# A change to a kernel

A Trainium2 kernel in raw Bass. Each change is traced through the code before it is run; then its result is given, and at the end why.

## The inputs

From the reference program:

~~~python
kernel_name = 'mk_adaln_ffn_d1_seqx_r8_5de5d0'
~~~

The reference program's inputs, by name, type and shape:

~~~text
x: float32 [32, 32, 256]
cond_2048: float32 [32, 256]
L0_cond_ada_w: float32 [256, 1536]
L0_cond_ada_b: float32 [1536]
L0_cond_qkv_w: float32 [256, 6144]
L0_cond_qkv_b: float32 [6144]
L0_cond_out_w: float32 [2048, 256]
L0_cond_out_b: float32 [256]
L0_cond_ffn_w1: float32 [256, 1024]
L0_cond_ffn_b1: float32 [1024]
L0_cond_ffn_w2: float32 [1024, 256]
L0_cond_ffn_b2: float32 [256]
L0_ffn_w1: float32 [1024, 256]
L0_ffn_g1: float32 [256]
L0_ffn_w2: float32 [1024, 256]
L0_ffn_g2: float32 [256]
L0_ffn_w3: float32 [256, 1024]
L0_ffn_g3: float32 [1024]
~~~

## The kernel

This version passes the check below. Parts that the changes do not touch are left out, as marked.

~~~python
from contextlib import ExitStack
import concourse.bass as bass
from concourse import mybir
F32 = mybir.dt.float32
F32R = mybir.dt.float32r
BF16 = mybir.dt.bfloat16
ALU = mybir.AluOpType
ACT = mybir.ActivationFunctionType
AX = mybir.AxisListType
P = 128
LN_EPS = 1e-6
RMS_EPS = 1e-8
# ... lines 13 to 24 left out
def adaln_bitffn(nc, x, cond, ada_w, ada_b, qkv_w, qkv_b, out_w, out_b, ffn_w1, ffn_b1, ffn_w2, ffn_b2,
                 w1, g1, w2, g2, w3, g3, out):
    NB, TB, D = x.shape
# ... lines 28 to 32 left out
    H = INNER // DH
    HG = 4
    NG = H // HG
    GC = HG * DH
    MLP = ffn_w1.shape[1]
    MT = MLP // P
# ... lines 39 to 60 left out
    with ExitStack() as ctx:
# ... lines 62 to 69 left out
        NBIAS = 6 * KD + 3 * H + MT
# ... lines 71 to 89 left out
        f2_hi = sb("f2_hi", [P, MT, D], F32R)
        f2_lo = sb("f2_lo", [P, MT, D], F32R)
# ... lines 92 to 110 left out
        w3t = sb("w3t", [P, MT, D], BF16)
# ... lines 112 to 122 left out
        h_hi = sb("h_hi", [P, MT, QT], F32R)
        h_lo = sb("h_lo", [P, MT, QT], F32R)
# ... lines 125 to 143 left out
        hf = work[:, 0:MT * QT].rearrange("p (m t) -> p m t", m=MT)
# ... lines 145 to 154 left out
        hqt_bf = bf_work[:, 2 * D:4 * D].bitcast(BF16).rearrange("p (m t) -> p m t", m=MT)
        hsq_dump = work[:, TW + MLP:TW + MLP + 2 * D].bitcast(BF16)
        late_h = w_stage[:, 0:2 * MLP].rearrange("p (i c) -> p i c", i=2)
        late_xa = w_stage[:, 2 * MLP:2 * MLP + 2 * D].rearrange("p (i d) -> p i d", i=2)
        late_dump = w_stage[:, 2 * MLP + 2 * D:2 * MLP + 4 * D].bitcast(BF16)
        late_rows = wo_stage[:, :, :].rearrange("p h d -> p (h d)")
        late_hq = late_rows[:, 0:2 * D].bitcast(BF16)
        late_hqt = late_rows[:, 2 * D:4 * D].bitcast(BF16).rearrange("p (m t) -> p m t", m=MT)
# ... lines 163 to 181 left out
        late_z_banks = ((wide_bank, proj_bank), (wide_bank, proj_bank))
# ... lines 183 to 297 left out
        def _(sp):
# ... lines 299 to 307 left out
            def load_next_qk(u, hg):
                for c in range(HALVES):
                    sp.wait_ge(qk_hi, HALVES * u + c + 1)
                    sp.wait_ge(qk_lo, HALVES * u + c + 1)
                    load_qk((hg + 1) % NG, c)
            def load_next_v(u, hg):
                sp.wait_ge(vw_hi, u + 1)
                sp.wait_ge(vw_lo, u + 1)
                load_v((hg + 1) % NG)
            def load_wo(hg):
                sp.dma_start(wo_stage[:, :, :], wo_d[:, hg * HG:(hg + 1) * HG, :]).then_inc(wo_in, 16)
            def load_next_wo(u, hg):
                sp.wait_ge(wo_hi_made, u + 1)
                sp.wait_ge(wo_lo_made, u + 1)
                load_wo((hg + 1) % NG)
# ... lines 323 to 370 left out
            sp.dma_start(f2_stage.rearrange("p (m c) -> p m c", m=MT), ffn2_d).then_inc(f2_in, 16)
# ... lines 372 to 383 left out
            with sp.Fori(0, NQ - 2) as g:
                Q = g + 1
                for hg in range(NG):
                    load_next_qk(NG * Q + hg, hg)
                    if hg == 1:
                        next_gate1(Q)
                    load_next_v(NG * Q + hg, hg)
                    load_next_wo(NG * Q + hg - 1, (hg - 1) % NG)
# ... lines 392 to 395 left out
            for hg in range(NG):
                if hg < NG - 1:
                    load_next_qk(NG * Q + hg, hg)
                if hg == 1:
                    next_gate1(Q)
                if hg < NG - 1:
                    load_next_v(NG * Q + hg, hg)
                load_next_wo(NG * Q + hg - 1, (hg - 1) % NG)
# ... lines 404 to 409 left out
        def _(pe):
# ... lines 411 to 418 left out
            def qk_unit(u, h, first=False):
# ... lines 420 to 425 left out
                elif not first:
# ... lines 427 to 463 left out
            def out_proj(u, t, hg):
# ... lines 465 to 469 left out
                three_pass(out_bank[:, t * D:(t + 1) * D],
                           [(at_hi[:, t, h, :], at_lo[:, t, h, :], wo_hi[:, h, :], wo_lo[:, h, :])
                            for h in range(HG)], start=(hg == 0 and t == 0),
                           stop=(hg == NG - 1 and t == 1)).then_inc(out_mm, 1)
# ... lines 474 to 512 left out
            def tern_turn(p):
# ... lines 514 to 518 left out
                for b in range(2):
                    dst = (wide_bank[0], turn_bank)[b][:, :].bitcast(BF16)
                    for m in range(MT):
# ... lines 522 to 527 left out
            for hg in range(NG):
# ... lines 529 to 553 left out
                elif hg == 1:
                    tern_totals()
                elif hg == 3:
# ... lines 557 to 564 left out
            def ffn1(b, banks=wide_bank):
                pe.wait_ge(f1_lo_made, KD)
                pe.wait_ge(x2_hi_made, b + 1)
                pe.wait_ge(x2_lo_made, b + 1)
                for m in range(MT):
                    pair = m // 2
                    if m % 2 == 0 and pair >= 2:
                        pe.wait_ge(gelu_done, MT * b + 2 * (pair - 1))
                    cols = slice(m * P, (m + 1) * P)
                    mm = three_pass(banks[pair % 2][:, (m % 2) * QT:(m % 2 + 1) * QT],
                                    [(f1_hi[:, k, cols], f1_lo[:, k, cols], x2_hi[:, k, :], x2_lo[:, k, :])
                                     for k in range(KD)])
                    if m % 2 == 1:
                        mm.then_inc(ffn1_mm, 1)
            def ffn2(b, t):
                pe.wait_ge(h_hi_made, (MT // 2) * (b + 1))
                pe.wait_ge(h_lo_made, (MT // 2) * (b + 1))
                pe.wait_ge(f2_lo_made, 2)
                pe.wait_ge(x2_scaled, b + 1)
                tok = slice(t * P, (t + 1) * P)
                three_pass(ffn2_bank[t][:, 0:D],
                           [(h_hi[:, m, tok], h_lo[:, m, tok], f2_hi[:, m, :], f2_lo[:, m, :])
                            for m in range(MT)]).then_inc(ffn2_mm, 1)
            def end_ffn2(b):
                last = MT // 2 - 1
                for j in range(MT // 2):
                    pe.wait_ge(h_hi_made, (MT // 2) * b + j + 1)
                    pe.wait_ge(h_lo_made, (MT // 2) * b + j + 1)
# ... lines 593 to 600 left out
            def q_turn(b, t):
                pe.wait_ge(q_ready, 2 * b + t + 1)
                pe.wait_ge(ffn2_read, 2 * b + 2)
                if t == 1:
                    pe.wait_ge(q_kept, 2 * b + 1)
                dst = turn_bank[:, t * D:(t + 1) * D].bitcast(BF16)
                for i in range(2):
                    for k in range(KD):
                        mm = pe.transpose(dst[:, (i * KD + k) * P:(i * KD + k + 1) * P],
                                          q_bf[:, t, i, k * P:(k + 1) * P], ident_bf[:, :])
                mm.then_inc(q_turned, 1)
            def z_product(b, t, c, banks=wide_bank, read=None):
                if c == 0:
                    pe.wait_ge(q_kept, 2 * b + t + 1)
                if read is not None:
                    pe.wait_ge(h_ready, 4 * b + read)
                for i in range(2):
                    for k in range(KD):
                        mm = pe.matmul(banks[i][:, :], qt_bf[:, t, i * KD + k, :], w12t[:, i, k, c * MC:(c + 1) * MC],
                                       start=(k == 0), stop=(k == KD - 1))
                mm.then_inc(z_mm, 1)
            def hq_turn(b, t, dst=turn_bank, rows=hq_bf):
# ... lines 623 to 627 left out
                for m in range(MT):
# ... lines 629 to 631 left out
            def last_product(b, t, dst, rows=hqt_bf):
                pe.wait_ge(hq_kept, 2 * b + t + 1)
                for m in range(MT):
                    mm = pe.matmul(dst[:, 0:D], rows[:, m, :], w3t[:, m, :], start=(m == 0), stop=(m == MT - 1))
                mm.then_inc(last_mm, 1)
            with pe.Fori(0, NQ - 2) as g:
                u = NG * (g + 1)
                x1_wait(g + 1)
                for h in range(HG):
                    qk_unit(u, h)
                v_unit(u, 0)
                for t in range(2):
                    attend(u - 1, t)
                v_unit(u, 1)
                for t in range(2):
                    out_proj(u - 1, t, NG - 1)
                for t in range(2):
                    score(u, t)
                for h in range(HG - 1):
                    qk_unit(u + 1, h)
                x2_turn(g)
                qk_unit(u + 1, HG - 1)
                v_unit(u + 1, 0)
                for t in range(2):
                    attend(u, t)
                v_unit(u + 1, 1)
                ffn1(g)
                pe.wait_ge(out_read, 2 * (g + 1))
                for t in range(2):
                    out_proj(u, t, 0)
                for t in range(2):
                    score(u + 1, t)
                for t in range(2):
                    ffn2(g, t)
                for h in range(HG):
                    qk_unit(u + 2, h)
                v_unit(u + 2, 0)
                for t in range(2):
                    attend(u + 1, t)
                v_unit(u + 2, 1)
                q_turn(g, 0)
                z_product(g, 0, 0)
                out_proj(u + 1, 0, 1)
                z_product(g, 0, 1, read=1)
                out_proj(u + 1, 1, 1)
                q_turn(g, 1)
                z_product(g, 1, 0, read=2)
                for t in range(2):
                    score(u + 2, t)
                z_product(g, 1, 1, read=3)
                for h in range(HG):
                    qk_unit(u + 3, h)
                for t in range(2):
                    v_unit(u + 3, t)
                hq_turn(g, 0)
                for t in range(2):
                    attend(u + 2, t)
                pe.wait_ge(h_ready, 4 * g + 4)
                last_product(g, 0, wide_bank[0])
                for t in range(2):
                    out_proj(u + 2, t, 2)
                hq_turn(g, 1)
                for t in range(2):
                    score(u + 3, t)
                last_product(g, 1, wide_bank[1])
            a, b = NQ - 2, NQ - 1
            for hg in range(NG):
                u = NG * b + hg
                if hg == 0:
                    x1_wait(b)
                for h in range(HG):
                    qk_unit(u, h)
                    if hg == 1 and h == HG - 2:
                        x2_turn(a)
                v_unit(u, 0)
                for t in range(2):
# ... lines 708 to 732 stand in the diff
                pe.wait_ge(h_ready, 4 * a + 3)
                last_product(a, t, wide_bank[t], late_hqt)
            pe.wait_ge(hq_kept, 2 * b)
            for t in range(2):
                q_turn(b, t)
                for c in range(2):
                    if t + c == 0:
                        pe.wait_ge(h_ready, 4 * b)
                    elif t == 1 and c == 0:
                        pe.wait_ge(out_ready, 2 * b)
                    z_product(b, t, c, end_z_banks[t][c], read=1 if t + c == 2 else None)
            for t in range(2):
                hq_turn(b, t, end_hq_bank[t])
                last_product(b, t, end_last_bank[t])
        @block.vector
        def _(dve):
            own = Count(startup_steps)
            def after(n):
                dve.wait_ge(startup_steps, n)
            dve.wait_ge(ident_made, 2)
            dve.tensor_copy(ident_bf[:, :], ident[:, :]).then_inc(ident_bf_made, 1)
            def x_stats(i):
                dve.wait_ge(x_in[i], 16)
                for t in (2 * i, 2 * i + 1):
                    n = own.up(dve.bn_stats(bn[:, t, :], xin[:, t, :]))
                for t in (2 * i, 2 * i + 1):
                    after(n)
                    n = own.up(dve.bn_aggr(mv[:, t, :], bn[:, t, :]))
                after(n)
                dve.tensor_scalar(var_eps[:, 2 * i:2 * i + 2], mv[:, 2 * i:2 * i + 2, 1], LN_EPS, None,
                                  ALU.add).then_inc(var_ready, 1)
            def x_norm(i):
                dve.wait_ge(rstd_ready, i + 1)
                if i >= 2:
                    dve.wait_ge(x_turned, i - 1)
                for t in (2 * i, 2 * i + 1):
                    dve.tensor_scalar(xn[:, t % 4, :], xin[:, t, :], mv[:, t, 0:1], rstd[:, t:t + 1], ALU.subtract,
                                      ALU.mult).then_inc(xn_ready, 1)
            def x1_scale(i):
                def cols(j):
                    return ada_t[:, j:j + KD, i * QB:(i + 1) * QB].unsqueeze(3).broadcast_to([P, KD, QB, TB])
                dve.wait_ge(x_turned, i + 1)
                place = (i - 1) % NQ
                d4 = x1[:, :, place * QT:(place + 1) * QT].rearrange("p k (b t) -> p k b t", b=QB)
                s4 = (turn_bank, wide_bank[0])[i % 2][:, :].rearrange("p (k b t) -> p k b t", k=KD, b=QB)
                n = own.up(dve.tensor_tensor(d4, s4, cols(KD), ALU.mult))
                after(n)
                dve.tensor_tensor(d4, d4, cols(0), ALU.add).then_inc(x1_ready, 1)
            def x1_split(Q, place):
                src = x1[:, :, bass.ds(place * QT, QT)]
                dve.tensor_copy(x1_hi[:, :, :], src).then_inc(x1_hi_made, 1)
                dve.wait_ge(x1_hi_made, Q + 1)
                dve.tensor_tensor(x1_lo[:, :, :], src, x1_hi[:, :, :].bitcast(F32), ALU.subtract).then_inc(x1_lo_made, 1)
            def ada_columns(i, src):
                dve.wait_ge(ada_mm, i + 1)
                dst = ada_t[:, 2 * KD * i:2 * KD * (i + 1), :]
                first = 3 * KD * i
                n = own.up(dve.tensor_tensor(
                    dst, src[:, 0:2 * KD * NB].rearrange("p (j b) -> p j b", j=2 * KD),
                    bias_cols[:, first:first + 2 * KD].unsqueeze(2).broadcast_to([P, 2 * KD, NB]), ALU.add))
                after(n)
                dve.tensor_scalar(dst[:, KD:, :], dst[:, KD:, :], 1.0, None, ALU.add).then_inc(ada_made, 1)
            def split_qk(u, c, first=False):
                s = slice(c * CH, (c + 1) * CH)
                dve.wait_ge(qkw_in[c], 32 * (u + 1))
                if not first:
                    dve.wait_ge(projected, NPROJ * (u - 1) + 2 * (c + 1))
                dve.tensor_copy(w_hi[:, s], w_stage[:, s]).then_inc(qk_hi, 1)
# ... lines 801 to 832 left out
            def keep_v(u, hg, t, first=False):
                dve.wait_ge(projected, NPROJ * u + HG + t + 1)
                if not first:
                    dve.wait_ge(attended, 2 * u - 1 + t)
                dve.tensor_tensor(v_sb[:, t, :], proj_bank[t][:, :], bv_row[:, hg * GC:(hg + 1) * GC],
                                  ALU.add).then_inc(v_kept, 1)
# ... lines 839 to 890 left out
            for t in range(2):
                keep_v(0, 0, t, first=True)
# ... lines 893 to 906 left out
            for t in range(2):
                keep_v(1, 1, t)
# ... lines 909 to 918 left out
            for t in range(2):
                keep_v(2, 2, t)
# ... lines 921 to 930 left out
            for t in range(2):
                keep_v(3, 3, t)
            dve.wait_ge(projected, NPROJ * NG)
# ... lines 934 to 939 left out
            def residual(b, steps, xa=xa):
                dve.wait_ge(gate1_in, 16 * BPT * (b + 1))
                dve.wait_ge(out_mm, 2 * NG * (b + 1))
# ... lines 943 to 975 left out
            def h_high(b, j):
                dve.wait_ge(gelu_done, MT * b + 2 * j + 2)
                dve.tensor_copy(h_hi[:, 2 * j:2 * j + 2, :], hf[:, 2 * j:2 * j + 2, :]).then_inc(h_hi_made, 1)
            def ffn_residual(b, t, rows=None, xa=xa):
                src = ffn2_bank[t][:, 0:D] if rows is None else rows
                if t == 0:
                    dve.wait_ge(gate2_in, 16 * BPT * (b + 1))
                dve.wait_ge(ffn2_mm, 2 * b + (t + 1 if rows is None else 2))
                dve.tensor_tensor(ffn_tmp, src, b2_row[:, :], ALU.add).then_inc(ffn2_read, 1)
                dve.wait_ge(ffn2_read, 2 * b + t + 1)
                dve.tensor_tensor(ffn_tmp, ffn_tmp, gate2[:, t, :], ALU.mult).then_inc(gate2_read, 1)
                dve.wait_ge(gate2_read, 2 * b + t + 1)
                dve.tensor_tensor(xa[:, t, :], xa[:, t, :], ffn_tmp, ALU.add).then_inc(xc_ready, 1)
                dve.wait_ge(xc_ready, 2 * b + t + 1)
            def quantise_max(b, t, steps, xa=xa):
                xc = xa[:, t, :]
                n = steps.up(dve.tensor_tensor(xg[:, t], xc.unsqueeze(1).broadcast_to([P, 2, D]), g12_row[:, :, :],
                                               ALU.mult))
                ffn_after(n)
                maxima = steps.up(dve.tensor_reduce(amax[:, t, :], xg[:, t], AX.X, ALU.max, apply_absolute_value=True))
                dve.wait_ge(sq_ready, 2 * b + t + 1)
                dve.tensor_scalar(mean_sq[:, t:t + 1], sq_sum[:, t:t + 1], 1.0 / D, RMS_EPS, ALU.mult,
                                  ALU.add).then_inc(ms_ready, 1)
                return maxima
            def quantise_round(b, t, steps, maxima):
                dve.wait_ge(rms_ready, 2 * b + t + 1)
                ffn_after(maxima)
                n = steps.up(dve.tensor_scalar(qmax[:, t, :], amax[:, t, :], rms[:, t:t + 1], QUANT_FLOOR, ALU.mult,
                                               ALU.max))
                ffn_after(n)
                n = steps.up(dve.reciprocal(qrec[:, t, :], qmax[:, t, :]))
                ffn_after(n)
                n = steps.up(dve.tensor_scalar(qscale[:, t, :], qrec[:, t, :], rms[:, t:t + 1], 127.0, ALU.mult,
                                               ALU.mult))
                dve.wait_ge(ln_done, 1)
                steps.up(dve.scalar_tensor_tensor(deq[:, t, :], qmax[:, t, :], 0.5 / 127.0, alpha[:, 0:2], ALU.mult,
                                                  ALU.mult))
                ffn_after(n)
                for i in range(2):
                    dve.tensor_scalar(xg[:, t, i, :], xg[:, t, i, :], qscale[:, t, i:i + 1], ROUND, ALU.mult,
                                      ALU.add).then_inc(q_rounded, 1)
            def hidden(b, t, c, banks=wide_bank, h_sb=h_sb):
                cols = slice(c * MC, (c + 1) * MC)
                dve.wait_ge(silu_done, 4 * b + 2 * t + c + 1)
                dve.scalar_tensor_tensor(h_sb[:, t, cols], banks[1][:, :], deq[:, t, 1:2], swish[:, cols],
                                         ALU.mult, ALU.mult).then_inc(h_ready, 1)
            def hidden_max(b, t, steps, h_sb=h_sb):
                h = h_sb[:, t, :]
                dve.wait_ge(h_ready, 4 * b + 2 * t + 2)
                dve.wait_ge(hsq_ready, 2 * b + t + 1)
                dve.tensor_scalar(hmean_sq[:, t:t + 1], hsq_sum[:, t:t + 1], 1.0 / MLP, RMS_EPS, ALU.mult,
                                  ALU.add).then_inc(hms_ready, 1)
                dve.wait_ge(g3_in, 16)
                n = steps.up(dve.tensor_tensor(h, h, g3_row[:, :], ALU.mult))
                ffn_after(n)
                return steps.up(dve.tensor_reduce(hamax[:, t:t + 1], h, AX.X, ALU.max, apply_absolute_value=True))
            def hidden_round(b, t, steps, maximum, h_sb=h_sb):
                h = h_sb[:, t, :]
                dve.wait_ge(hrms_ready, 2 * b + t + 1)
                ffn_after(maximum)
                n = steps.up(dve.tensor_scalar(hqmax[:, t:t + 1], hamax[:, t:t + 1], hrms[:, t:t + 1], QUANT_FLOOR,
                                               ALU.mult, ALU.max))
                ffn_after(n)
                n = steps.up(dve.reciprocal(hqrec[:, t:t + 1], hqmax[:, t:t + 1]))
                ffn_after(n)
                n = steps.up(dve.tensor_scalar(hqscale[:, t:t + 1], hqrec[:, t:t + 1], hrms[:, t:t + 1], 127.0,
                                               ALU.mult, ALU.mult))
                steps.up(dve.tensor_scalar(hdeq[:, t:t + 1], hqmax[:, t:t + 1], 0.5 / 127.0, alpha[:, 2:3], ALU.mult,
                                           ALU.mult))
                ffn_after(n)
                dve.tensor_scalar(h, h, hqscale[:, t:t + 1], ROUND, ALU.mult, ALU.add).then_inc(hq_rounded, 1)
# ... lines 1047 to 1051 left out
            with dve.Fori(0, NQ - 2) as g:
                u = NG * (g + 1)
# ... lines 1054 to 1064 left out
                for t in range(2):
                    keep_v(u, 0, t)
# ... lines 1067 to 1081 left out
                keep_v(u + 1, 1, 0)
                for j in range(MT // 2):
                    h_high(g, j)
                keep_v(u + 1, 1, 1)
                split_v(u + 2)
                split_wo(u + 1)
                for t in range(2):
                    softmax_shift(u + 1, t)
                for t in range(2):
                    ffn_residual(g, t)
                    softmax_norm(u + 1, t)
                maxima = [quantise_max(g, t, steps) for t in range(2)]
                for t in range(2):
                    quantise_round(g, t, steps, maxima[t])
                for t in range(2):
                    at_low(u + 1, t)
                for c in range(HALVES):
                    split_qk(u + 3, c)
                keep_v(u + 2, 2, 0)
                hidden(g, 0, 0)
                keep_v(u + 2, 2, 1)
                hidden(g, 0, 1)
                split_wo(u + 2)
                hidden(g, 1, 0)
                softmax_shift(u + 2, 0)
                split_v(u + 3)
                softmax_shift(u + 2, 1)
                hidden(g, 1, 1)
                hidden_round(g, 0, steps, hidden_max(g, 0, steps))
                for t in range(2):
                    softmax_norm(u + 2, t)
                maximum = hidden_max(g, 1, steps)
                for t in range(2):
                    at_low(u + 2, t)
                hidden_round(g, 1, steps, maximum)
                split_qk(u + 4, 0)
                split_qk(u + 4, 1)
                for t in range(2):
                    keep_v(u + 3, 3, t)
                dve.wait_ge(projected, NPROJ * (u + NG))
                x1_split(g + 2, g + 1)
                for t in range(2):
                    output(g, t, wide_bank[t])
            assert steps.n == FFN_STEPS, steps.n
            a, b = NQ - 2, NQ - 1
            u = NG * b
            steps = Count(ffn_steps, FFN_STEPS * a)
            for t in range(2):
                softmax_shift(u - 1, t)
            split_v(u)
            split_wo(u - 1)
            for t in range(2):
                softmax_norm(u - 1, t)
            for c in range(HALVES):
                split_qk(u + 1, c)
            for t in range(2):
                at_low(u - 1, t)
            for t in range(2):
                keep_v(u, 0, t)
            split_v(u + 1)
            residual(a, steps)
            for t in range(2):
                softmax_shift(u, t)
            for t in range(2):
                x2_norm(a, t)
            split_wo(u)
            for t in range(2):
                softmax_norm(u, t)
            x2_scale(a)
            x2_low(a)
            for c in range(HALVES):
# ... lines 1153 to 1160 stand in the diff
                softmax_shift(u + 1, t)
            for t in range(2):
                softmax_norm(u + 1, t)
            for c in range(HALVES):
                split_qk(u + 3, c)
            for t in range(2):
                at_low(u + 1, t)
            for t in range(2):
                keep_v(u + 2, 2, t)
# ... lines 1170 to 1218 stand in the diff
            for c in range(2):
                hidden(b, 0, c, end_z_banks[0][c])
            maximum = hidden_max(b, 0, steps)
            hidden(b, 1, 0, end_z_banks[1][0])
            hidden_round(b, 0, steps, maximum)
            hidden(b, 1, 1, end_z_banks[1][1])
            hidden_round(b, 1, steps, hidden_max(b, 1, steps))
            for t in range(2):
                output(b, t, end_last_bank[t])
        @block.scalar
        def _(act):
            def keep_qk(u, hg, h):
                act.wait_ge(projected, NPROJ * u + h + 1)
                for s, dst in enumerate((q_t, k_t)):
                    c = QKVB + s * H + hg * HG + h
                    act.activation(dst[:, h, :], proj_bank[h % 2][:, s * QT:(s + 1) * QT], ACT.Identity,
                                   bias=bias_cols[:, c:c + 1]).then_inc(qk_kept, 1)
            def gather(u, t):
                act.wait_ge(scored, 2 * u + t + 1)
                src = att_bank[t][:, :].rearrange("p (h c) -> p h c", h=HG)
                for j in range(BPT):
                    r = slice(j * TB, (j + 1) * TB)
                    act.copy(scores[r, t, :, :], src[r, :, r]).then_inc(gathered, 1)
            def exponent(u, t):
                act.wait_ge(shifted, 2 * u + t + 1)
                act.activation(scores[:, t, :, :], scores[:, t, :, :], ACT.Exp, scale=SM_SCALE).then_inc(exp_done, 1)
            def at_high(u, t):
                act.wait_ge(attended, 2 * u + t + 1)
                act.copy(at_hi[:, t, :, :], att_bank[t][:, :].rearrange("p (h c) -> p h c", h=HG)).then_inc(at_hi_made, 1)
            def keep_and_exponent(u, hg):
                keep_qk(u, hg, 0)
                exponent(u - 1, 0)
                keep_qk(u, hg, 1)
                exponent(u - 1, 1)
                keep_qk(u, hg, 2)
                keep_qk(u, hg, 3)
            def tern_abs(p):
                i = TERN_ORDER[p]
                act.wait_ge(tern_in[i], 16)
                if p >= 1:
                    act.wait_ge(abs_ready, p)
                act.activation(abs_dump, tern_stage[i], ACT.Abs, accum_out=abs_sum[:, i:i + 1]).then_inc(abs_ready, 1)
            act.wait_ge(cols_made, 2)
            for h in range(HG):
                keep_qk(0, 0, h)
            tern_abs(0)
            for t in range(2):
                gather(0, t)
            def tern_keep(p):
                i = TERN_ORDER[p]
                for b in range(2):
                    act.wait_ge(tern_turned, 2 * p + b + 1)
                    src = (wide_bank[0], turn_bank)[b][:, :].bitcast(BF16)
                    if i < 2:
                        ins = act.copy(w12t[:, i, b, :], src)
                    else:
                        ins = act.copy(w3t[:, :, b * P:(b + 1) * P], src.rearrange("p (m c) -> p m c", m=MT))
                    ins.then_inc(tern_kept, 1)
            def high_f1(k):
                act.wait_ge(f1_in[k], 16)
                act.copy(f1_hi[:, k, :], f1_stage[k]).then_inc(f1_hi_made, 1)
            keep_and_exponent(1, 1)
            for t in range(2):
                at_high(0, t)
            tern_abs(1)
            tern_abs(2)
            for t in range(2):
                gather(1, t)
# ... lines 1287 to 1299 left out
            for j in range(2):
                m = slice(j * MT // 2, (j + 1) * MT // 2)
                act.copy(f2_hi[:, m, :], f2_stage.rearrange("p (m c) -> p m c", m=MT)[:, m, :]).then_inc(f2_hi_made, 1)
# ... lines 1303 to 1310 left out
            def gelu(b, banks=wide_bank):
                act.wait_ge(f2_lo_made, 2)
                for m in range(MT):
                    act.wait_ge(ffn1_mm, (MT // 2) * b + m // 2 + 1)
                    act.activation(hf[:, m, :], banks[m // 2 % 2][:, (m % 2) * QT:(m % 2 + 1) * QT], ACT.Gelu,
                                   bias=bias_cols[:, B1 + m:B1 + m + 1]).then_inc(gelu_done, 1)
            def square(b, t, xa=xa):
                act.wait_ge(xc_ready, 2 * b + t + 1)
                if t == 1:
                    act.wait_ge(sq_ready, 2 * b + 1)
                act.activation(sq_dump, xa[:, t, :], ACT.Square, accum_out=sq_sum[:, t:t + 1]).then_inc(sq_ready, 1)
            def convert(b, t):
                act.wait_ge(q_rounded, 2 * (2 * b + t + 1))
                act.activation(q_bf[:, t], xg[:, t], ACT.Copy, bias=-ROUND).then_inc(q_ready, 1)
            def keep_q(b, t):
                act.wait_ge(q_turned, 2 * b + t + 1)
                act.copy(qt_bf[:, t, :, :], turn_bank[:, t * D:(t + 1) * D].bitcast(BF16).rearrange(
                    "p (j t) -> p j t", j=2 * KD)).then_inc(q_kept, 1)
            def silu(b, t, c, banks=wide_bank):
                act.wait_ge(z_mm, 4 * b + 2 * t + c + 1)
                if t == 1:
                    act.wait_ge(h_ready, 4 * b + c + 1)
                act.activation(swish[:, c * MC:(c + 1) * MC], banks[0][:, :], ACT.Silu,
                               scale=deq[:, t, 0:1]).then_inc(silu_done, 1)
            def square_hidden(b, t, h_sb=h_sb, dump=hsq_dump):
                act.wait_ge(h_ready, 4 * b + 2 * t + 2)
                act.wait_ge(q_ready, 2 * b + 2)
                if t == 1:
                    act.wait_ge(hsq_ready, 2 * b + 1)
                act.activation(dump, h_sb[:, t, :], ACT.Square, accum_out=hsq_sum[:, t:t + 1]).then_inc(hsq_ready, 1)
            def convert_hidden(b, t, h_sb=h_sb, rows=hq_bf):
                act.wait_ge(hq_rounded, 2 * b + t + 1)
                if t == 1:
                    act.wait_ge(hq_turned, 2 * b + 1)
                act.activation(rows, h_sb[:, t, :], ACT.Copy, bias=-ROUND).then_inc(hq_ready, 1)
            def keep_hq(b, t, src=turn_bank, dst=hqt_bf):
                act.wait_ge(hq_turned, 2 * b + t + 1)
                if t == 1:
                    act.wait_ge(last_mm, 2 * b + 1)
                act.copy(dst, src[:, :].bitcast(BF16).rearrange("p (m t) -> p m t", m=MT)).then_inc(hq_kept, 1)
            with act.Fori(0, NQ - 2) as g:
                u = NG * (g + 1)
                keep_and_exponent(u, 0)
                for t in range(2):
                    at_high(u - 1, t)
                for t in range(2):
                    gather(u, t)
                keep_qk(u + 1, 1, 0)
                keep_qk(u + 1, 1, 1)
                for t in range(2):
                    exponent(u, t)
                keep_qk(u + 1, 1, 2)
                keep_qk(u + 1, 1, 3)
                x2_high(g)
                for t in range(2):
                    at_high(u, t)
                gelu(g)
                for t in range(2):
                    gather(u + 1, t)
                for t in range(2):
                    exponent(u + 1, t)
                for t in range(2):
                    square(g, t)
                    keep_qk(u + 2, 2, t)
                keep_qk(u + 2, 2, 2)
                keep_qk(u + 2, 2, 3)
                convert(g, 0)
                for t in range(2):
                    at_high(u + 1, t)
                keep_q(g, 0)
                convert(g, 1)
                silu(g, 0, 0)
                silu(g, 0, 1)
                keep_q(g, 1)
                square_hidden(g, 0)
                silu(g, 1, 0)
                for t in range(2):
                    gather(u + 2, t)
                silu(g, 1, 1)
                for t in range(2):
                    exponent(u + 2, t)
                for h in range(HG):
                    keep_qk(u + 3, 3, h)
                square_hidden(g, 1)
                convert_hidden(g, 0)
                keep_hq(g, 0)
                for t in range(2):
                    at_high(u + 2, t)
                convert_hidden(g, 1)
                keep_hq(g, 1)
                for t in range(2):
                    gather(u + 3, t)
            a, b = NQ - 2, NQ - 1
            for hg in range(NG):
                u = NG * b + hg
                keep_and_exponent(u, hg)
                if hg == 1:
# ... lines 1408 to 1432 stand in the diff
            convert_hidden(a, 0, late_h, late_hq)
            keep_hq(a, 0, dst=late_hqt)
            for t in range(2):
                convert(b, t)
            convert_hidden(a, 1, late_h, late_hq)
            keep_hq(a, 1, dst=late_hqt)
            keep_q(b, 0)
            for c in range(2):
                silu(b, 0, c, end_z_banks[0][c])
            keep_q(b, 1)
            square_hidden(b, 0)
            for c in range(2):
                silu(b, 1, c, end_z_banks[1][c])
            square_hidden(b, 1)
            for t in range(2):
                convert_hidden(b, t)
                keep_hq(b, t, end_hq_bank[t])
        @block.gpsimd
        def _(pool):
            pool.memset(ident[:, :], 0.0).then_inc(ident_made, 1)
            pool.wait_ge(ident_made, 1)
            pool.affine_select(out=ident[:, :], in_=ident[:, :], compare_op=ALU.not_equal, fill=1.0, base=0,
                               pattern=[[-1, P]], channel_multiplier=1).then_inc(ident_made, 1)
            pool.memset(minus_half[:, :], -0.5).then_inc(const_made, 1)
            pool.memset(ones[:, :], 1.0).then_inc(const_made, 1)
            pool.memset(probs_t[:, :, :, :].rearrange("p a b c -> p (a b c)"), 0.0).then_inc(probs_zeroed, 1)
            pool.wait_ge(const_made, 2)
            def inv_sqrt(dst, src, made):
                pool.tensor_tensor(dst, src, minus_half[:, 0:src.shape[1]], ALU.pow).then_inc(made, 1)
            def x_rstd(i):
                pool.wait_ge(var_ready, i + 1)
                inv_sqrt(rstd[:, 2 * i:2 * i + 2], var_eps[:, 2 * i:2 * i + 2], rstd_ready)
            def low_half(u, c):
                s = slice(c * CH, (c + 1) * CH)
                pool.wait_ge(qk_hi, HALVES * u + c + 1)
                pool.tensor_tensor(w_lo[:, s], w_stage[:, s], w_hi[:, s].bitcast(F32), ALU.subtract).then_inc(qk_lo, 1)
            def low_qk(u):
                for c in range(HALVES):
                    low_half(u, c)
            def low_v(u):
                pool.wait_ge(vw_hi, u + 1)
                pool.tensor_tensor(w_lo[:, SLOT:], w_stage[:, SLOT:], w_hi[:, SLOT:].bitcast(F32),
                                   ALU.subtract).then_inc(vw_lo, 1)
            def low_wo(u):
                pool.wait_ge(wo_hi_made, u + 1)
                pool.tensor_tensor(wo_lo[:, :, :], wo_stage[:, :, :], wo_hi[:, :, :].bitcast(F32),
                                   ALU.subtract).then_inc(wo_lo_made, 1)
            def low_f1(k):
                pool.wait_ge(f1_hi_made, k + 1)
                pool.tensor_tensor(f1_lo[:, k, :], f1_stage[k], f1_hi[:, k, :].bitcast(F32),
                                   ALU.subtract).then_inc(f1_lo_made, 1)
            x_rstd(0)
            low_qk(0)
            x_rstd(1)
            low_v(0)
            low_qk(1)
            low_v(1)
            low_wo(0)
            x_rstd(2)
            x_rstd(3)
            for u in range(1, NG):
                low_qk(u + 1)
                if u + 1 < NG:
                    low_v(u + 1)
                    low_wo(u)
                if u >= 2:
                    low_f1(u - 2)
            for j in range(2):
                m = slice(j * MT // 2, (j + 1) * MT // 2)
                pool.wait_ge(f2_hi_made, j + 1)
                pool.tensor_tensor(f2_lo[:, m, :], f2_stage.rearrange("p (m c) -> p m c", m=MT)[:, m, :],
                                   f2_hi[:, m, :].bitcast(F32), ALU.subtract).then_inc(f2_lo_made, 1)
            def x2_rstd(b):
                for t in range(2):
                    pool.wait_ge(var2_ready, 2 * b + t + 1)
                    inv_sqrt(rstd[:, t:t + 1], var_eps[:, t:t + 1], rstd2_ready)
            def h_low(b):
                for j in range(MT // 2):
                    m = slice(2 * j, 2 * j + 2)
                    pool.wait_ge(h_hi_made, (MT // 2) * b + j + 1)
                    pool.tensor_tensor(h_lo[:, m, :], hf[:, m, :], h_hi[:, m, :].bitcast(F32),
                                       ALU.subtract).then_inc(h_lo_made, 1)
            def rms_of(b, t):
                pool.wait_ge(ms_ready, 2 * b + t + 1)
                inv_sqrt(rms[:, t:t + 1], mean_sq[:, t:t + 1], rms_ready)
            def hidden_rms(b, t):
                pool.wait_ge(hms_ready, 2 * b + t + 1)
                inv_sqrt(hrms[:, t:t + 1], hmean_sq[:, t:t + 1], hrms_ready)
            with pool.Fori(0, NQ - 2) as g:
                u = NG * (g + 1)
                low_v(u)
                low_wo(u - 1)
                low_qk(u + 1)
                low_v(u + 1)
                x2_rstd(g)
                low_wo(u)
                low_qk(u + 2)
                h_low(g)
                low_v(u + 2)
                low_wo(u + 1)
                for t in range(2):
                    rms_of(g, t)
                low_qk(u + 3)
                low_wo(u + 2)
                hidden_rms(g, 0)
                low_v(u + 3)
                hidden_rms(g, 1)
                low_half(u + 4, 0)
                low_half(u + 4, 1)
# ... lines 1542 to 1562 stand in the diff
        "L0_cond_out_b", "L0_cond_ffn_w1", "L0_cond_ffn_b1", "L0_cond_ffn_w2", "L0_cond_ffn_b2", "L0_ffn_w1",
        "L0_ffn_g1", "L0_ffn_w2", "L0_ffn_g2", "L0_ffn_w3", "L0_ffn_g3"]
_OUT = ((32, 32, 256), "float32")
def kernel(**inputs):
    import numpy as np
    import concourse.bacc as bacc
    from concourse.bass_utils import run_bass_kernel_spmd
    nc = bacc.Bacc("TRN2", target_bir_lowering=False, num_devices=1)
    arrays, args = {}, []
    for name in _INS:
        a = np.ascontiguousarray(inputs[name])
        arrays[f"in_{name}"] = a
        args.append(nc.dram_tensor(f"in_{name}", a.shape, mybir.dt.from_np(a.dtype), kind="ExternalInput").ap())
    shape, dtype = _OUT
    args.append(nc.dram_tensor("out_0", shape, mybir.dt.from_np(np.dtype(dtype)), kind="ExternalOutput").ap())
    adaln_bitffn(nc, *args)
    r = run_bass_kernel_spmd(nc, [arrays], core_ids=[0])
    return r.results[0]["out_0"]
~~~

## The check

Each version is built for the chip and then run in the instruction-level simulator with its race detector on. The run must end, and the outputs must be finite and agree with the reference within bounds. A version can fail by a data race, a semaphore race, a deadlock, NaN or inf, wrong values, a read of memory that it has not written, or a refusal by the build. The simulator fills memory that was never written with NaN and refuses most reads of bytes that still belong to an earlier tile.

## Change 1, to the kernel above

~~~diff
--- before.py
+++ after.py
@@ -708,25 +708,27 @@
                     attend(u - 1, t)
                 v_unit(u, 1)
                 if hg == 1:
+                    ffn1(a)
                     pe.wait_ge(out_read, 2 * b)
-                if hg == NG - 1:
-                    ffn1(a)
+                elif hg == 2:
+                    for t in range(2):
+                        ffn2(a, t)
                 for t in range(2):
                     out_proj(u - 1, t, (hg - 1) % NG)
                 for t in range(2):
                     score(u, t)
-            for t in range(2):
-                ffn2(a, t)
+            q_turn(a, 0)
+            for c in range(2):
+                z_product(a, 0, c, late_z_banks[0][c])
+            q_turn(a, 1)
             for t in range(2):
                 attend(u, t)
             for t in range(2):
                 out_proj(u, t, NG - 1)
+            for c in range(2):
+                z_product(a, 1, c, late_z_banks[1][c], read=c + 1)
             x2_turn(b, att_bank[0])
             ffn1(b, end_ffn1_bank)
-            for t in range(2):
-                q_turn(a, t)
-                for c in range(2):
-                    z_product(a, t, c, late_z_banks[t][c], read=c + 1 if t == 1 else None)
             end_ffn2(b)
             for t in range(2):
                 hq_turn(a, t, rows=late_hq)
@@ -1153,8 +1155,10 @@
                 split_qk(u + 2, c)
             for t in range(2):
                 at_low(u, t)
-            for t in range(2):
-                keep_v(u + 1, 1, t)
+            keep_v(u + 1, 1, 0)
+            for j in range(MT // 2):
+                h_high(a, j)
+            keep_v(u + 1, 1, 1)
             split_v(u + 2)
             split_wo(u + 1)
             for t in range(2):
@@ -1170,49 +1174,46 @@
             split_v(u + 3)
             split_wo(u + 2)
             for t in range(2):
+                ffn_residual(a, t)
+            for t in range(2):
                 softmax_shift(u + 2, t)
             for t in range(2):
                 softmax_norm(u + 2, t)
+            maxima = [quantise_max(a, t, steps) for t in range(2)]
             for t in range(2):
                 at_low(u + 2, t)
             for t in range(2):
+                quantise_round(a, t, steps, maxima[t])
+            for t in range(2):
                 keep_v(u + 3, 3, t)
-            for j in range(MT // 2):
-                h_high(a, j)
             u = u + 3
             for t in range(2):
                 softmax_shift(u, t)
             split_wo(u)
             for t in range(2):
                 softmax_norm(u, t)
+            hidden(a, 0, 0, late_z_banks[0][0], late_h)
             for t in range(2):
                 at_low(u, t)
-            ffn_residual(a, 0)
-            ffn_residual(a, 1)
+            hidden(a, 0, 1, late_z_banks[0][1], late_h)
             residual(b, steps, late_xa)
-            maxima = [quantise_max(a, 0, steps), None]
             for t in range(2):
                 x2_norm(b, t, late_xa)
-            maxima[1] = quantise_max(a, 1, steps)
             x2_scale(b, att_bank[0])
             x2_low(b)
-            for t in range(2):
-                quantise_round(a, t, steps, maxima[t])
+            for c in range(2):
+                hidden(a, 1, c, late_z_banks[1][c], late_h)
             for j in range(MT // 2):
                 m = slice(2 * j, 2 * j + 2)
                 h_high(b, j)
                 dve.wait_ge(h_hi_made, (MT // 2) * b + j + 1)
                 dve.tensor_tensor(h_lo[:, m, :], hf[:, m, :], h_hi[:, m, :].bitcast(F32), ALU.subtract).then_inc(h_lo_made, 1)
-            for t in range(2):
-                for c in range(2):
-                    hidden(a, t, c, late_z_banks[t][c], late_h)
+            hidden_round(a, 0, steps, hidden_max(a, 0, steps, late_h), late_h)
             for t in range(2):
                 ffn_residual(b, t, out_bank[:, t * D:(t + 1) * D], late_xa)
             maxima = [quantise_max(b, t, steps, late_xa) for t in range(2)]
-            maximum = hidden_max(a, 0, steps, late_h)
             for t in range(2):
                 quantise_round(b, t, steps, maxima[t])
-            hidden_round(a, 0, steps, maximum, late_h)
             hidden_round(a, 1, steps, hidden_max(a, 1, steps, late_h), late_h)
             for t in range(2):
                 output(a, t, wide_bank[t])
@@ -1408,25 +1409,28 @@
                     x2_high(a)
                 for t in range(2):
                     at_high(u - 1, t)
-                if hg == NG - 1:
+                if hg == 1:
                     gelu(a)
                 for t in range(2):
                     gather(u, t)
+                if hg == 2:
+                    for t in range(2):
+                        square(a, t)
+            for t in range(2):
+                convert(a, t)
             for t in range(2):
                 exponent(u, t)
+            keep_q(a, 0)
+            silu(a, 0, 0, late_z_banks[0][0])
+            silu(a, 0, 1, late_z_banks[0][1])
+            keep_q(a, 1)
             for t in range(2):
                 at_high(u, t)
-            for t in range(2):
-                square(a, t)
+            square_hidden(a, 0, late_h, late_dump)
+            for c in range(2):
+                silu(a, 1, c, late_z_banks[1][c])
             x2_high(b)
-            for t in range(2):
-                convert(a, t)
             gelu(b, end_ffn1_bank)
-            for t in range(2):
-                keep_q(a, t)
-                for c in range(2):
-                    silu(a, t, c, late_z_banks[t][c])
-            square_hidden(a, 0, late_h, late_dump)
             square_hidden(a, 1, late_h, late_dump)
             for t in range(2):
                 square(b, t, late_xa)
@@ -1542,21 +1546,22 @@
             a, b = NQ - 2, NQ - 1
             for hg in range(NG):
                 u = NG * b + hg
+                if hg == 2:
+                    h_low(a)
                 low_v(u)
                 low_wo(u - 1)
                 if hg < NG - 1:
                     low_qk(u + 1)
                 if hg == 0:
                     x2_rstd(a)
-            h_low(a)
+            for t in range(2):
+                rms_of(a, t)
             low_wo(u)
             x2_rstd(b)
-            for t in range(2):
-                rms_of(a, t)
+            hidden_rms(a, 0)
             for t in range(2):
                 rms_of(b, t)
-            for t in range(2):
-                hidden_rms(a, t)
+            hidden_rms(a, 1)
             for t in range(2):
                 hidden_rms(b, t)
 _INS = ["x", "cond_2048", "L0_cond_ada_w", "L0_cond_ada_b", "L0_cond_qkv_w", "L0_cond_qkv_b", "L0_cond_out_w",
~~~

### Trace

1. Hunks in order.
 - PE: `ffn1(a)` moves from hg 3 to hg 1 and `ffn2(a,t)` to hg 2. `q_turn(a,0)`, `z_product(a,0,c)` and `q_turn(a,1)` go ahead of the last `attend`. `z_product(a,1,c)` goes after the last `out_proj`, before `x2_turn(b)` and `ffn1(b)`. Touched: wide_bank, proj_bank, turn_bank.
 - DVE 1153: `h_high(a,j)` goes between the two `keep_v(u+1,1,·)`.
 - DVE 1170: `ffn_residual(a)`, `quantise_max(a)` and `quantise_round(a)` precede `keep_v(u+3,3,t)`; `hidden(a,·,·)` is spread around `at_low` and `residual(b)`; `hidden_round(a,0)` moves ahead of `ffn_residual(b)`.
 - ACT: `gelu(a)` at hg 1, `square(a)` at hg 2, then `convert`, `exponent`, `keep_q`, `silu` and `square_hidden(a,0)` before `x2_high(b)` and `gelu(b)`.
 - Pool: `h_low(a)` at hg 2; `rms_of(a)` before the last `low_wo`; `hidden_rms(a,0)` before `rms_of(b)`.
 Below, U = NG*b, with units U to U+3.

2. Does `ffn1(a)` at hg 1 meet an earlier reader of wide_bank? The previous block leaves `last_product(g,t,wide_bank[t])` there, read by `output(g,t,wide_bank[t])` on DVE. `ffn1` waits for `x2_lo_made, b + 1`, and DVE issues `x2_low(a)` after those outputs. DVE is strict FIFO by the Trainium skill's VectorE queue statement. The steady loop runs the same sequence: v_unit(u+1,1), ffn1(g), the out_read wait, out_proj. No new overlap there.

3. hg 1 as a cycle. DVE issues `keep_v(U+1,1,0)`, then `h_high(a,0..)`, which wait for `gelu_done`. ACT reaches `gelu(a)` after `at_high(U,t)`, ahead of `gather(U+1)`. PE reaches `ffn1(a)` after `v_unit(U+1,1)` and needs no second `keep_v` first. Inside `ffn1`, pair 2 waits only for earlier gelus. Thus gelu feeds h_high, then `keep_v(U+1,1,1)`, and every wait points backwards.

4. `ffn2(a)` at hg 2 needs all MT/2 h_hi and h_lo increments. Pool runs `low_qk(U+2)` at hg 1, then `h_low(a)`, then `low_v(U+2)`, the loop's order. `split_qk(U+2)` stands before `h_high(a)` on DVE, so Pool can arrive. ffn2_bank's definition is left out. After `ffn2(a)` DVE issues `ffn_residual(a)`, preceded by `split_wo(U+2)`, which can need `out_proj(U+1)`; PE runs that right after ffn2, whose waits do not depend on it. This closes.

5. Does the quantisation before the last `keep_v` deadlock? `quantise_max(a,t)` waits `sq_ready`; ACT issues `square(a,t)` after `gather(U+2)`, which needs `score(U+2)` on PE at hg 2. Before it, DVE's `softmax_norm(U+2)` needs exponents from ACT's hg 3, after `square(a,1)`, which needs only `xc_ready` from `ffn_residual`. `at_low(U+2)` needs attend(U+2), after `v_unit(U+3,0)`, whose low half Pool makes at hg 3. `quantise_round` waits for `rms_of(a)`, placed on Pool after `low_v(U+3)` and `low_wo(U+2)`; both high halves were split earlier. No cycle.

6. The removed distance: `z_product(a,0,1)` writes proj_bank, and formerly `attend(U+3)` and more stood in front. Can it overwrite the V sums before `keep_v(U+3,3,t)` reads them? `q_turn(a,0)` needs only `q_ready` at 2a+1, made before `keep_v`, so it gives no cover. However `z_product(a,0,0)` executes `pe.wait_ge(q_kept, 2 * b + t + 1)`. ACT issues `keep_q(a,0)` after `exponent(U+3,0)` and `exponent(U+3,1)`. These wait `shifted, 2 * u + t + 1`; DVE runs `softmax_shift(U+3)` after both `keep_v(U+3,3,t)`. The chain keep_v, shifted, exponent, q_kept, PE orders the bank. The `keep_qk` reads are earlier on ACT too.

7. Same place as a cycle: `softmax_shift(U+3)` needs `gather(U+3)`, which ACT issues before `convert(a,t)`. `q_turn(a,1)` needs both converts and `keep_q(a,0)`. `attend(U+3)` follows, and ACT's `keep_q(a,1)` precedes `at_high(U+3)`. DVE's `hidden(a,0,0)` precedes `at_low(U+3)` but needs only silu(a,0,0), already possible. `out_proj(U+3)` gets its low weights from Pool's `low_wo(u)` after `rms_of(a)`. All satisfied.

8. `hidden(a,0,0)` now writes late_h, that is w_stage columns 0 to 2*MLP, earlier. Could Pool's `low_qk` or `low_v(U+3)` still read w_stage? silu waits z_mm, and PE issues that product after qk_unit and v_unit of U+3. The waits on qk_lo and vw_lo inside those helpers are left out. The printed `keep_qk` and `keep_v` of U+3 read their results, which presuppose the low halves. The printed SP tail skips qk and V loads at hg 3, so no DMA follows. The same chain serves late_dump and late_xa.

9. z(a,1): `read=c + 1` waits for h_ready 4a+1 and 4a+2, the hidden(a,0,c) that free wide_bank and proj_bank. silu(a,1,c) waits for 4a+c+1 before overwriting swish. DVE has both hidden(a,0,c) ahead of `residual(b)`, so PE is not held by the latter.

10. Does `ffn1(b, end_ffn1_bank)` now overlap unread z sums? `hidden(a,1,c)` reads wide_bank[1] and proj_bank[1] after `x2_low(b)`, so ffn1(b)'s waits do not cover those reads. The definition of end_ffn1_bank is left out; the call departs from default wide_bank, and att_bank is free by then, since DVE's last `at_low` calls and `x2_scale(b, att_bank[0])` precede `x2_low(b)`, for which `ffn1(b)` waits. A fault needs proj_bank (or a wide bank) in that name; no printed line shows it.

11. End order. ACT does silu(a,1,c), then x2_high(b), gelu(b); DVE does x2_scale(b), x2_low(b), hidden(a,1,c), h_high(b). Of the DVE items, each ACT item needs only earlier ones. hidden_max(a,0) needs square_hidden(a,0), issued before. Pool's hidden_rms(a,0) comes after x2_rstd(b), then rms_of(b), then hidden_rms(a,1), matching DVE's order.

12. Shared buffers. deq is rewritten by `quantise_round(b)` after both hidden(a,1,c) waited on silu_done. late_hq lies in wo_stage; `residual(b)` waits all out_mm, hence wo_lo was consumed, before hidden_round(a,0) lets convert_hidden write. xg(a) is read by convert(a) on ACT before gelu(b), and before the silu that hidden(a,0,0) awaits. Whether swish shares `work` with the scratch of `residual(b)` or x2_norm(b) is in left-out lines.

13. Step counters: ffn_steps is raised by DVE alone; each `ffn_after` value comes from the moved calls in program order, so no value goes stale.

14. Weighing: no printed wait forms a cycle and none of the followed accesses is unordered. The riskiest new access is z_product(a,0,1) into proj_bank before the last attend, closed by `pe.wait_ge(q_kept, 2 * b + t + 1)` through `exponent` and `shifted`. The remaining doubt is a race through end_ffn1_bank or swish. The forecast is a pass.

Verdict before the run: it passes the check (chance of passing: 73 in 100).

### Result

The version passed the check.

## Why change 1 passed

A near version deadlocked:

~~~text
DeadlockException: Deadlock detected!
simulate(): machine quiescent with 13 timeline(s) still parked — deadlock:
  Core 0: DVE waits for PL, PL waits for DVE.
  The program has branches, so an instruction said to be still to come may never run.
  Core 0: DVE is stuck at I-3995 (EventSemaphore, just before kernel.py:1038): hrms_ready (Sem208) is 4 and must be >= 5. PL I-5025 (TensorTensor, kernel.py:1465) would add 1, but comes 2 instructions after I-5021, where PL is stuck; 3 more instructions would add to it.
[cut]
~~~

From that version to this one:

~~~diff
--- before.py
+++ after.py
@@ -711,11 +711,11 @@
                     ffn1(a)
                     pe.wait_ge(out_read, 2 * b)
-                for t in range(2):
-                    out_proj(u - 1, t, (hg - 1) % NG)
-                for t in range(2):
-                    score(u, t)
-                if hg == 1:
+                elif hg == 2:
                     for t in range(2):
                         ffn2(a, t)
+                for t in range(2):
+                    out_proj(u - 1, t, (hg - 1) % NG)
+                for t in range(2):
+                    score(u, t)
             q_turn(a, 0)
             for c in range(2):
@@ -1169,6 +1169,4 @@
                 split_qk(u + 3, c)
             for t in range(2):
-                ffn_residual(a, t)
-            for t in range(2):
                 at_low(u + 1, t)
             for t in range(2):
@@ -1176,4 +1174,6 @@
             split_v(u + 3)
             split_wo(u + 2)
+            for t in range(2):
+                ffn_residual(a, t)
             for t in range(2):
                 softmax_shift(u + 2, t)
@@ -1547,8 +1547,8 @@
             for hg in range(NG):
                 u = NG * b + hg
+                if hg == 2:
+                    h_low(a)
                 low_v(u)
                 low_wo(u - 1)
-                if hg == 2:
-                    h_low(a)
                 if hg < NG - 1:
                     low_qk(u + 1)
@@ -1559,8 +1559,8 @@
             low_wo(u)
             x2_rstd(b)
+            hidden_rms(a, 0)
             for t in range(2):
                 rms_of(b, t)
-            for t in range(2):
-                hidden_rms(a, t)
+            hidden_rms(a, 1)
             for t in range(2):
                 hidden_rms(b, t)
~~~

The easiest place to break is the Pool tail. DVE now runs `hidden_round(a, 0, steps, hidden_max(a, 0, steps, late_h), late_h)` before `ffn_residual(b, ...)` and `quantise_max(b, ...)`. `hidden_round` waits `hrms_ready, 2 * b + t + 1`; the message's 5 gives a = 2, hence b = 3. That increment comes from Pool's `hidden_rms(a, 0)`.

In the near version both `rms_of(b, t)` stood before it. `rms_of(b, 0)` waits for `ms_ready` at 2·3 + 0 + 1 = 7, raised by `quantise_max(b, 0)`, which DVE issues only after `hidden_round(a, 0)`. Each queue waited for the other.

The message names DVE at `hrms_ready` 4, needing 5, and Pool I-5025 two instructions after the stuck I-5021. Likely these are `hidden_rms(a, 0)` and `rms_of(b, 0)`, with `rms_of(b, 1)` between; the "3 more instructions" fit the remaining `hidden_rms` calls for (a,1), (b,0) and (b,1).

Here `hidden_rms(a, 0)` precedes the `rms_of(b, t)` loop, and `hidden_rms(a, 1)` follows it, as `hidden_round(a, 1)` follows `quantise_round(b, t)` on DVE. The rule comes from the code: on two in-order queues, waits must be served in matching order where the item served earlier itself waits for work that the other queue issues only after its own wait. The Trainium skill gives strict FIFO for VectorE and GpSimdE.

The trace in hindsight. The forecast was right. Step 11 decided it: "Pool's hidden_rms(a,0) comes after x2_rstd(b), then rms_of(b), then hidden_rms(a,1), matching DVE's order". It did not spell out the cycle that the opposite order makes, and step 14 ranked another access as riskiest.

Step 6 is false in "needs only q_ready at 2a+1": `q_turn` also waits `ffn2_read, 2 * b + 2`, which is 6 for a = 2, beside `q_ready` at 5. Its "made before `keep_v`" is unsupported too: ACT raises `q_ready` in `convert(a, 0)`, after `gather(U+3)`, and no printed line orders that before `keep_v`; only `q_rounded` comes earlier on DVE's queue. Its closing chain through `q_kept` stands. Step 5 is too narrow in saying that `square(a,1)` "needs only `xc_ready`": it also waits `sq_ready, 2 * b + 1`, which ACT's own earlier `square(a,0)` raises, so its conclusion stands.

Step 10 rested on the left-out `end_ffn1_bank`, step 12 on the left-out place of swish, and step 8 partly on left-out waits. The result shows no fault through those names under this check; it settles nothing about a chip.

To carry over. When a tail is reordered so that one engine's work for an earlier block precedes a later block's, list the waits of each pair of in-order queues side by side and check that the helper queue (here Pool's `rms_of` and `hidden_rms`) serves them in the order in which the other queue asks.
